# A change to a kernel

A Trainium2 kernel in Tile. Each change is traced through the code before it is run; then its result is given, and at the end why.

## The inputs

From the reference program:

~~~python
kernel_name = 'mk_macaron_d2_jaxref_r8_13ceb9'
~~~

The reference program's inputs, by name, type and shape:

~~~text
L0_attn_x: float32 [8, 256, 128]
L0_attn_w_qkv: float32 [384, 128]
L0_attn_b_qkv: float32 [384]
L0_attn_w_lepe: float32 [128, 1, 3]
L0_attn_b_lepe: float32 [128]
L0_ffn_router_w: float32 [64, 128]
L0_ffn_w_gate: float32 [64, 128, 96]
L0_ffn_w_up: float32 [64, 128, 96]
L0_ffn_w_down: float32 [64, 96, 128]
L0_ffn_ws_gate_up: float32 [128, 192]
L0_ffn_ws_down: float32 [96, 128]
L1_attn_Wq: float32 [128, 1024]
L1_attn_bq: float32 [1024]
L1_attn_Wk: float32 [128, 1024]
L1_attn_Wv: float32 [128, 1024]
L1_attn_Wproj: float32 [1024, 128]
L1_attn_bproj: float32 [128]
L1_attn_Wr: float32 [128, 160]
L1_attn_br: float32 [160]
L1_attn_b_nd: float32 [10, 128]
L1_ffn_Wg: float32 [128, 8]
L1_ffn_bg: float32 [8]
L1_ffn_W1: float32 [8, 128, 512]
L1_ffn_b1: float32 [8, 512]
L1_ffn_W2: float32 [8, 512, 128]
L1_ffn_b2: float32 [8, 128]
~~~

## The kernel

This version passes the check below. Parts that the changes do not touch are left out, as marked.

~~~python
import itertools
import math
from contextlib import ExitStack
import numpy as np
import concourse.bass as bass
import concourse.tile as tile
from concourse import mybir
from concourse._compat import with_exitstack
from concourse.masks import make_identity
F32 = mybir.dt.float32
I32 = mybir.dt.int32
AF = mybir.ActivationFunctionType
ALU = mybir.AluOpType
AX = mybir.AxisListType
PSUM = bass.MemoryType.PSUM
DRAM = bass.MemoryType.DRAM
P = 128
T = 2048
NT = T // P
C = 128
NB0 = 8
N0 = 256
# ... lines 23 to 28 left out
ZW = 512
LARGE = 12582912.0
XW = C + 2 * E0
H1 = 16
DQ = 64
NR = 10
MAXLEN = 128
NEG = -1000000000.0
# ... lines 37 to 43 stand in the diff
        self.turn = 0
        nc = self.nc
        self.const = ctx.enter_context(tc.tile_pool(name="const", bufs=1))
        const = self.const
        self.X = const.tile([P, NT, C], F32, name="X")
# ... lines 49 to 51 left out
        self.I = const.tile([P, P], F32, name="I")
        make_identity(nc, self.I)
        self.eps = const.tile([P, 1], F32, name="eps")
# ... lines 55 to 60 left out
    def layernorm(self, pool, psum, tag, xnT, keep=None):
# ... lines 62 to 68 left out
        rs = pool.tile([P, NT], F32, name="ln_rs")
        nc.scalar.activation(rs, mv[:, :, 1], AF.Sqrt, bias=self.eps)
        nc.vector.reciprocal(rs, rs)
        for q in range(4):
            ps = psum.tile([P, 512], F32, tag=tag, name="ln_ps")
# ... lines 74 to 81 left out
    def load_l0(self, pool):
# ... lines 83 to 102 left out
        w["zero"] = pool.tile([P, ZW], F32, name="zeros0")
# ... lines 104 to 129 left out
        w["same"] = pool.tile([P, 16], F32, name="w_same")
# ... lines 131 to 165 left out
    def _l0_ffn(self, s, rows, y8):
        nc, tc, w = self.nc, self.tc, self.w0
        big = s.enter_context(tc.tile_pool(name="f0_big", bufs=1))
# ... lines 169 to 173 left out
        psx = s.enter_context(tc.tile_pool(name="f0_psx", bufs=2, space=PSUM))
        NS = E0 // 4
        def gathered(n):
            G = pool.tile([P, 2, XW], F32, name="G", bufs=8)
# ... lines 178 to 186 left out
        def turned(n, G):
            pt = psx.tile([P, 2, P], F32, tag="pt", name="ptx")
            for k in range(2):
                nc.tensor.transpose(pt[:, k, :], G[:, k, 0:C], self.I)
            xb = pool.tile([P, 2 * P], F32, name="xb")
# ... lines 192 to 217 left out
        def hidden_T(h):
            pt = psx.tile([F0, 2, P], F32, tag="pth", name="pth")
# ... lines 220 to 224 left out
        def results(n, hT, wc, to):
            py = psx.tile([P, 2, C], F32, tag="py", name="py")
# ... lines 227 to 238 left out
            for k in range(2):
                i = nc.gpsimd.indirect_dma_start(
# ... lines 241 to 244 left out
                    bounds_check=K0 * T - 1,
# ... lines 246 to 248 left out
        def shared(b):
# ... lines 250 to 259 left out
            ps = psx.tile([P, 2, C], F32, tag="py", name="psh")
# ... lines 261 to 268 left out
        turn, hid, hidT = {}, {}, {}
        aside = None
        for n in range(NS + 3):
# ... lines 272 to 282 left out
            if n >= 3:
                _, wc, to = turn.pop(n - 3)
# ... lines 285 to 287 left out
    def l0_lists(self, s, xnT, toki, rows):
        nc, tc, w = self.nc, self.tc, self.w0
        big = s.enter_context(tc.tile_pool(name="l0_big", bufs=1))
# ... lines 291 to 298 left out
        rs = big.tile([P, NT], F32, name="rs")
# ... lines 300 to 303 left out
        upto = big.tile([P, NT, E0], F32, name="upto")
        psum = s.enter_context(tc.tile_pool(name="l0_ps", bufs=2, space=PSUM))
        acc = big.tile([P, 4, P], F32, name="acc")
        def quarter(q):
            cs = slice(4 * q, 4 * q + 4)
            full = [P, 4, E0]
            xg = pool.tile([P, 4, XW], F32, name="xg", bufs=3)
            pt = psum.tile([P, 512], F32, tag="pt", name="pt")
            for k in range(4):
                c = 4 * q + k
                nc.scalar.activation(
# ... lines 315 to 317 left out
                    bias=nb[:, c : c + 1],
# ... lines 319 to 324 left out
            pl = psum.tile(full, F32, tag="pg", name="pl")
# ... lines 326 to 331 left out
            pr = pool.tile(full, F32, name="pr", bufs=3)
# ... lines 333 to 340 left out
            sel = pool.tile(full, F32, name="sel", bufs=3)
# ... lines 342 to 372 left out
            at = pool.tile(full, F32, name="at")
# ... lines 374 to 404 left out
        self.in_turn([quarter(q) for q in range(4)])
        own = big.tile([P, 4, 8, 16], F32, name="own")
        sh = [P, 4, 8, 16]
# ... lines 408 to 413 left out
        pf = psum.tile([P, 512], F32, tag="pt", name="pf")
# ... lines 415 to 431 left out
    def _l0_attn(self, s, y8, y8_next, dr):
        nc, tc, w = self.nc, self.tc, self.w0
        big = s.enter_context(tc.tile_pool(name="a0_big", bufs=1))
        pool = s.enter_context(tc.tile_pool(name="a0", bufs=2))
        psum = s.enter_context(tc.tile_pool(name="a0_ps", bufs=1, space=PSUM))
        scale = 1.0 / math.sqrt(D0)
        def bank(name):
            return psum.tile([P, 512], F32, tag="ps", name=name, bufs=6)
        zero = big.tile([P, ZW], F32, name="zeros")
# ... lines 441 to 445 left out
        ys, lns, xns, xnT = {}, {}, {}, {}
        def load(c):
            ys[c] = pool.tile([P, K0 * C], F32, name="y8b")
# ... lines 449 to 455 left out
        def norm(b):
# ... lines 457 to 463 left out
            rs = pool.tile([P, 2], F32, name="ln_rs")
            nc.scalar.activation(rs, mv[:, :, 1], AF.Sqrt, bias=self.eps)
            lns[b] = mv, rs
        def normed(b):
            mv, rs = lns.pop(b)
            nc.vector.reciprocal(rs, rs)
            xs = self.X[:, 2 * b : 2 * b + 2, :]
            xn = pool.tile([P, 2, C], F32, name="ln_xn")
            for u in range(2):
                nc.vector.tensor_scalar(
                    xn[:, u, :], xs[:, u, :], mv[:, u, 0:1], rs[:, u : u + 1],
                    ALU.subtract, ALU.mult,
                )
            xns[b] = xn
        def normed_T(b):
            xn = xns.pop(b)
            ps = psum.tile([P, 512], F32, tag="pt", name="ln_ps")
# ... lines 481 to 484 left out
        NQ, NV = 2, 3
# ... lines 486 to 496 left out
        def heads_T(qk, which, name):
            dst = pool.tile([P, 4, N0], F32, name=name)
            for u in range(2):
                pt = bank("pth")
# ... lines 501 to 511 left out
        def project(b):
            v1 = V1[b % NV]
            f = pool.tile([P, 2, 3 * C], F32, name="qkv", bufs=1)
            for u in range(2):
                pq = bank("pq")
# ... lines 517 to 528 left out
        def rotate(b):
# ... lines 530 to 532 left out
            sh = [P, 2, 2 * H0, D0 // 2]
            r = Rs[b] = [pool.tile(sh, F32, name=f"rope{i}", bufs=1) for i in range(4)]
            for u in range(2):
                one = sh[:1] + sh[2:]
                cos, sin = (w["rope"][:, k, u, :].unsqueeze(1).to_broadcast(one) for k in range(2))
                x1, x2 = mv[:, u, :, :, 0], mv[:, u, :, :, 1]
                for i, (x, y) in enumerate(((x1, cos), (x2, sin), (x1, sin), (x2, cos))):
                    nc.gpsimd.tensor_tensor(r[i][:, u], x, y, ALU.mult)
        def place(b):
            qk, r = QK[b % NQ], Rs.pop(b)
# ... lines 543 to 546 left out
        def lepe(b):
            pv = psum.tile([P, 512], F32, tag="pt", name="pv")
# ... lines 549 to 565 left out
        def lepe_add(b):
            le, _ = les.pop(b)
            pl = psum.tile([P, 512], F32, tag="pt", name="pl")
# ... lines 569 to 574 left out
        def products(first, second):
            todo, out = [], {}
            for jj in range(2):
                if first is not None:
                    b, i = first
                    h, jp = 2 * i + jj, i % 2
                    ps = out[0, jj] = bank("ps1").rearrange("p (u n) -> p u n", u=2)
                    todo.append((ps, i // 2, 2 * jp + jj, QTs[b], KTs[b], None))
                if second is not None:
                    b, i = second
                    jp = 1 - i % 2
                    ps = out[1, jj] = bank("ps2").rearrange("p (u n) -> p u n", u=2)
# ... lines 587 to 602 left out
        def with_largest(b, g):
            qm = QMs[b, g] = pool.tile([P, N0], F32, name="QM", bufs=4)
            pt = psum.tile([P, 512], F32, tag="pt", name="ptm")
# ... lines 606 to 615 left out
                self._po = psum.tile([P, 2, N0], F32, tag="pa", name="po")
# ... lines 617 to 630 left out
        def finish(b):
            OT = OTs.pop(b)
            for u in range(2):
                pt = psum.tile([P, H0, 32], F32, tag=("pt", "pa")[u], name="ptb")
# ... lines 635 to 642 left out
                at = pool.tile([P, C], F32, name="at")
# ... lines 644 to 677 left out
        LAG = 4
# ... lines 679 to 733 left out
    def load_l1(self, pool):
# ... lines 735 to 754 left out
        w["ones"] = pool.tile([P, P], F32, name="w_ones")
# ... lines 756 to 767 left out
        def count(name, pattern, base, step, shape):
            w[name] = pool.tile(shape, F32, name=f"w_{name}")
            nc.gpsimd.iota(
                w[name],
                pattern,
                base=base,
# ... lines 774 to 790 stand in the diff
            w[key] = pool.tile([P, H1 * DQ], F32, name=f"w_{key}")
            nc.sync.dma_start(w[key], a[src])
            yield
        w["proj"] = pool.tile([P, H1 // 2, C], F32, name="w_proj")
        nc.sync.dma_start(w["proj"], a["L1_attn_Wproj"].rearrange("(k p) c -> p k c", p=P))
        yield
        w["bq"] = pool.tile([P, H1 // 2], F32, name="w_bq")
        nc.sync.dma_start(w["bq"], a["bq_t"])
        w["bproj"] = pool.tile([P, C], F32, name="w_bproj")
        nc.sync.dma_start(w["bproj"], a["L1_attn_bproj"].partition_broadcast(P))
        yield
        w["r"] = pool.tile([P, H1, NR], F32, name="w_r")
        nc.sync.dma_start(w["r"], a["L1_attn_Wr"].rearrange("c (h n) -> c h n", n=NR))
        w["rp"] = pool.tile([P, H1, 32], F32, name="w_rp")
        nc.gpsimd.memset(w["rp"], 0.0)
        nc.gpsimd.tensor_copy(w["rp"][:, :, 0:NR], w["r"])
        w["brp"] = pool.tile([P, 4], F32, name="w_brp")
        nc.gpsimd.memset(w["brp"], 0.0)
        w["bnd"] = pool.tile([P, MAXLEN], F32, name="w_bnd")
        nc.gpsimd.memset(w["bnd"], 0.0)
        for j in range(4):
            r = slice(32 * j, 32 * j + NR)
            yield
            nc.sync.dma_start(w["bnd"][r, :], a["b_nd_r"])
            for g in range(4):
                at = (4 * (g % 2) + j) * NR
                nc.sync.dma_start(
                    w["brp"][r, g : g + 1], a["br_t"][at : at + NR, g // 2 : g // 2 + 1]
                )
    def l1_fill(self, dr, neg, zero):
        nc = self.nc
        for row in dr["bias"]:
            for t in itertools.chain(*row):
                nc.sync.dma_start(
                    bass.AP(t.tensor, t.offset, [[2 * P, P], [2 * P * P, 4], [1, P]]),
# ... lines 826 to 843 stand in the diff
            y = pool.tile([P, G, K0, C], F32, name="y8g")
# ... lines 845 to 854 stand in the diff
            eng.tensor_tensor(X[:, 2:4], X[:, 2:4], y[:, 2:4, 0, :], ALU.add)
            nc.vector.tensor_tensor(X[:, 0:2], X[:, 0:2], ps, ALU.add)
        XS = pool.tile([P, G, XR], F32, name="XS")
        st = pool.tile([P, G, 6], F32, name="rt_st")
        mv = pool.tile([P, G, 2], F32, name="rt_mv")
        for g in range(G):
            nc.vector.bn_stats(st[:, g, :], X[:, g, :])
        for g in range(G):
            nc.vector.bn_aggr(mv[:, g, :], st[:, g, :])
        rs = pool.tile([P, G], F32, name="rt_rs")
        nc.scalar.activation(rs, mv[:, :, 1], AF.Sqrt, bias=self.eps)
        yield
        nc.vector.reciprocal(rs, rs)
# ... lines 868 to 874 stand in the diff
                nc.scalar.activation(
                    xn, X[:, g, :], AF.Identity, bias=nb[:, g : g + 1], scale=rs[:, g : g + 1]
                )
            else:
                nc.vector.tensor_scalar(
                    xn, X[:, g, :], mv[:, g, 0:1], rs[:, g : g + 1], ALU.subtract, ALU.mult
                )
            nc.tensor.transpose(pt[:, g * P : (g + 1) * P], xn, self.I)
# ... lines 883 to 889 stand in the diff
        nc.vector.tensor_tensor(lg, pl, w["bg"].unsqueeze(1).to_broadcast(full), ALU.add)
        m = pool.tile([P, G], F32, name="rt_m")
        nc.vector.tensor_reduce(m, lg, AX.X, ALU.max)
        pr = pool.tile(full, F32, name="rt_pr")
        nc.vector.tensor_tensor(pr, lg, m.unsqueeze(2).to_broadcast(full), ALU.subtract)
        nc.scalar.activation(pr, pr, AF.Exp)
        sh = [P, G, E1, E1]
        gt = pool.tile(sh, F32, name="rt_gt", bufs=1)
        eq = pool.tile(sh, F32, name="rt_eq", bufs=1)
        other = lg.unsqueeze(2).to_broadcast(sh)
        own = lg.unsqueeze(3).to_broadcast(sh)
        nc.vector.tensor_tensor(eq, other, own, ALU.is_equal)
        nc.vector.tensor_tensor(gt, other, own, ALU.is_gt)
        nc.vector.tensor_tensor(eq, eq, w["low"].unsqueeze(1).to_broadcast(sh), ALU.mult)
        nc.vector.tensor_tensor(gt, gt, eq, ALU.add)
        rank = pool.tile(full, F32, name="rt_rank")
        nc.vector.tensor_reduce(rank, gt, AX.X, ALU.add)
        sel = pool.tile(full, F32, name="rt_sel")
        nc.vector.tensor_scalar(sel, rank, 1.5, None, ALU.is_lt)
# ... lines 909 to 918 stand in the diff
        sm = pool.tile([P, G], F32, name="rt_sm")
        nc.vector.tensor_reduce(sm, pr, AX.X, ALU.add)
        nc.vector.tensor_tensor(pr, sel, pr, ALU.mult)
        nc.vector.tensor_reduce(m, pr, AX.X, ALU.add)
        nc.vector.scalar_tensor_tensor(m, sm, 1e-9, m, ALU.mult, ALU.add)
        nc.vector.reciprocal(m, m)
        nc.vector.scalar_tensor_tensor(
            XS[:, :, C : C + E1], pr, 0.5, m.unsqueeze(2).to_broadcast(full), ALU.mult, ALU.mult
        )
        nc.vector.tensor_tensor(
            XS[:, :, C + E1 : XR],
            rank,
            w["t2"][:, c0 : c0 + G].unsqueeze(2).to_broadcast(full),
            ALU.add,
        )
        one = pool.tile([P, G, 2, E1], F32, name="rt_one")
        for k in range(2):
            nc.vector.tensor_scalar(one[:, :, k, :], rank, float(k), None, ALU.is_equal)
        to = pool.tile(full, F32, name="rt_to")
        nc.vector.tensor_tensor(to, pf, w["row0"].unsqueeze(1).to_broadcast(full), ALU.add)
        nc.vector.tensor_tensor(
            one, one, to.unsqueeze(2).to_broadcast([P, G, 2, E1]), ALU.mult
        )
        at = pool.tile([P, G, 2], F32, name="rt_at")
        nc.vector.tensor_reduce(at, one, AX.X, ALU.add)
        ati = pool.tile([P, G, 2], I32, name="rt_ati")
        nc.vector.tensor_copy(ati, at)
# ... lines 946 to 966 stand in the diff
    def apart(self, inst, group):
# ... lines 968 to 982 stand in the diff
        nb = big.tile([P, E1], F32, name="nb")
        nc.vector.tensor_reduce(nb, nj, AX.X, ALU.add)
        ends = big.tile([P, E1], F32, name="ends")
        up = big.tile([P, E1, E1], F32, name="up")
        nc.vector.tensor_tensor(up, w["upto"], nb.unsqueeze(1).to_broadcast([P, E1, E1]), ALU.mult)
        nc.vector.tensor_reduce(ends, up, AX.X, ALU.add)
        past = big.tile([P, NBLK, E1 + 1], F32, name="past")
        nc.vector.memset(past[:, :, 0:1], 1.0)
        sh = [P, NBLK, E1]
        nc.vector.tensor_tensor(
            past[:, :, 1:],
            w["blk"].unsqueeze(2).to_broadcast(sh),
            ends.unsqueeze(1).to_broadcast(sh),
            ALU.is_ge,
        )
        tmp = big.tile(sh, F32, name="tmp")
        num = big.tile([P, 3, NBLK], F32, name="num")
        nc.vector.tensor_reduce(num[:, 0, :], past[:, :, 1:], AX.X, ALU.add)
        nc.vector.tensor_scalar(num[:, 0, :], num[:, 0, :], float(E1 - 1), None, ALU.min)
        nc.vector.tensor_tensor(tmp, past[:, :, 1:], nb.unsqueeze(1).to_broadcast(sh), ALU.mult)
        first = big.tile([P, NBLK], F32, name="first")
        nc.vector.tensor_reduce(first, tmp, AX.X, ALU.add)
        j = big.tile([P, NBLK], F32, name="j")
        nc.vector.tensor_tensor(j, w["blk"], first, ALU.subtract)
# ... lines 1007 to 1033 stand in the diff
                ints[0:1, which, i : i + k],
                engines=[engine],
                min_val=0,
                max_val=top,
                skip_runtime_bounds_check_because="counted from the blocks above, and clamped",
            )
            return vals
        SP, PE = mybir.EngineType.SP, mybir.EngineType.PE
        STEP = 8
        es, rs, ws = {}, {}, {}
        def weights(i):
# ... lines 1045 to 1051 stand in the diff
            )
            b1 = pool.tile([P, KF], F32, name="b1b", bufs=4)
            nc.sync.dma_start(
                b1, self.a["b1_t"][:, bass.ds(es[i], 1), :].rearrange("p e k -> p (e k)")
            )
# ... lines 1057 to 1066 stand in the diff
            own = pool.tile([P, 2, E1], F32, name="e_own")
            nc.vector.tensor_tensor(
                own,
                xb[:, C:XR].rearrange("p (k e) -> p k e", k=2),
                is_[:, i, :].unsqueeze(1).to_broadcast([P, 2, E1]),
                ALU.mult,
            )
            wv = pool.tile([P, 2], F32, name="e_wv", bufs=6)
            nc.vector.tensor_reduce(wv, own, AX.X, ALU.add)
            to = pool.tile([P, 1], I32, name="e_to", bufs=6)
            nc.vector.tensor_tensor(to, wv[:, 1:2], bad[:, i : i + 1], ALU.add)
# ... lines 1078 to 1103 stand in the diff
                    h[:, k, :],
                    w["2"][:, k * C :][:, bass.ds(ws[i], C)],
                    start=(k == 0),
                    stop=(k == KF - 1),
                )
# ... lines 1109 to 1122 stand in the diff
        last = None
        for i in range(NBLK + 1):
            if i + 3 < NBLK:
                ww[i + 3] = weights(i + 3)
                got[i + 3] = rows(i + 3)
            if i > 2:
                next(loads, None)
            if i + 1 < NBLK:
                tr[i + 1] = turned(i + 1, got.pop(i + 1))
            if i < NBLK:
                xT, wv, to = tr.pop(i)
                h = hidden(i, xT, *ww.pop(i))
# ... lines 1135 to 1175 stand in the diff
            X = self.X[:, 4 * q : 4 * q + 4, :]
            st = pool.tile([P, 4, 6], F32, name="ln_st")
            mv = pool.tile([P, 4, 2], F32, name="ln_mv")
            for k in range(4):
                nc.vector.bn_stats(st[:, k, :], X[:, k, :])
            for k in range(4):
                nc.vector.bn_aggr(mv[:, k, :], st[:, k, :])
            rs = pool.tile([P, 4], F32, name="ln_rs")
            nc.scalar.activation(rs, mv[:, :, 1], AF.Sqrt, bias=self.eps)
# ... lines 1185 to 1191 stand in the diff
                    xn, X[:, k, :], AF.Identity, bias=nb[:, k : k + 1], scale=rs[:, k : k + 1]
                )
                nc.tensor.transpose(ps[:, k * P : (k + 1) * P], xn, self.I)
            self.evac(0, xnT[:, q * 512 : (q + 1) * 512], ps)
# ... lines 1196 to 1202 stand in the diff
                            pr[32 * j : 32 * j + 32, i, :],
                            w["rp"][:, 4 * (2 * k + i) + j, :],
                            xnT[:, b * N0 : (b + 1) * N0],
                            start=True,
                            stop=True,
                        )
                gs = slice(2 * k, 2 * k + 2)
                nc.vector.tensor_tensor(
                    RT[:, gs, :], pr, w["brp"][:, gs].unsqueeze(2).to_broadcast([P, 2, N0]), ALU.add
# ... lines 1212 to 1219 stand in the diff
                        pg[j][:, g * P : (g + 1) * P],
                        RT[32 * j : 32 * j + 32, g, u * P : (u + 1) * P],
                        w["bnd"][32 * j : 32 * j + 32, :],
                        start=True,
                        stop=True,
                    )
            ESv = ES.rearrange("p (g j) d -> p j g d", j=4)
            for j in range(4):
                self.evac(j, ESv[:, j], pg[j].rearrange("p (g d) -> p g d", g=NQ))
            for g in range(NQ):
                t = gdram[b % 2][u][g]
                nc.sync.dma_start(
                    bass.AP(t.tensor, t.offset + P, [[2 * P, P], [2 * P * P, 4], [1, P]]),
                    ES[:, 4 * g : 4 * g + 4, :],
# ... lines 1234 to 1240 stand in the diff
                nc.sync.dma_start(
                    EX[:, :, cut],
                    bass.AP(t.tensor, at, [[2 * P - 1, P], [2 * P * P, 4], [1, (1 + u) * P]]),
                )
            return EX
        def queries(n):
            b, q = n // NQ, n % NQ
            xs = xnT[:, b * N0 : (b + 1) * N0]
# ... lines 1249 to 1255 stand in the diff
                        pq[:, i, :], w[key][:, hc * P : (hc + 1) * P], xs, start=True, stop=True
                    )
                if key == "k":
                    nc.scalar.copy(dst, pq)
                else:
                    for i in range(2):
                        hc = 2 * q + i
                        nc.vector.tensor_scalar(
                            dst[:, i, :], pq[:, i, :], w["bq"][:, hc : hc + 1], 0.125, ALU.add, ALU.mult
                        )
                out.append(dst)
            return out
        Vs = {}
        def values(n):
            b, u, m = n // 4, (n % 4) // 2, n % 2
# ... lines 1271 to 1277 stand in the diff
            self.evac(1, Vs[b][:, u, m * 512 : (m + 1) * 512], pv)
# ... lines 1279 to 1285 stand in the diff
                        out[2 * i + u, k] = ps[u][:, k * P : (1 + 2 * k) * P]
                        nc.tensor.matmul(
                            out[2 * i + u, k],
# ... lines 1289 to 1294 left out
        cuts = (slice(0, P), slice(P, 3 * P))
        def softmax(pss, EX):
# ... lines 1297 to 1299 left out
            for i in range(4):
                for k, cut in enumerate(cuts):
# ... lines 1302 to 1311 left out
                    nc.scalar.activation(
# ... lines 1313 to 1315 left out
                        bias=nm[:, i, k : k + 1],
# ... lines 1317 to 1319 left out
            for h in range(2):
                nc.vector.reciprocal(sm[:, 2 * h : 2 * h + 2, :], sm[:, 2 * h : 2 * h + 2, :])
                for i in (2 * h, 2 * h + 1):
                    for k, cut in enumerate(cuts):
                        eng = nc.vector if i % 2 else nc.gpsimd
                        eng.tensor_scalar(
                            L[:, i, cut], L[:, i, cut], sm[:, i, k : k + 1], None, ALU.mult
# ... lines 1327 to 1333 stand in the diff
                )
            self.evac(i, PT[:, i, :], pt[:, 0 : 3 * P])
        def weighted(n, PT, AT):
# ... lines 1337 to 1343 stand in the diff
                    nc.tensor.matmul(
                        pa[64 * u : 64 * u + 64, :],
                        V[:, 0, h * DQ : (h + 1) * DQ],
                        PT[:, 2 * i + u, 0:N0],
# ... lines 1348 to 1350 left out
                for u in range(2):
                    h = 2 * hc + u
                    nc.tensor.matmul(
                        pa[64 * u : 64 * u + 64, P:N0],
                        V[:, 1, h * DQ : (h + 1) * DQ],
                        PT[:, 2 * i + u, N0 : 3 * P],
                        start=False,
                        stop=True,
# ... lines 1359 to 1365 stand in the diff
                        pj[:, u, :],
                        AT[:, hc, u * P : (u + 1) * P],
                        w["proj"][:, hc, :],
                        start=(hc == 0),
                        stop=(hc == H1 // 2 - 1),
                    )
            xs = self.X[:, 2 * b : 2 * b + 2, :]
            o = pool.tile([P, 2, C], F32, name="o1")
            nc.vector.tensor_tensor(
# ... lines 1375 to 1397 stand in the diff
            m = n - LAG
            if n < N:
                pss = scores(*qk)
                if n + AHEAD < N:
                    EXs[n + AHEAD] = by_key(n + AHEAD)
# ... lines 1403 to 1407 left out
            if n < N:
                Ls[n] = softmax(pss, EXs.pop(n))
                if n + 1 < N:
                    qk = queries(n + 1)
# ... lines 1412 to 1414 left out
            if n + 2 < N:
                values(n + 2)
            if b + 2 < NB0:
                if q == 0:
                    RT = distances(b + 2)
                elif q < 3:
                    biases(b + 2, q - 1, RT)
            if m >= 0:
                if m % NQ == 0:
                    AT = pool.tile([P, H1 // 2, N0], F32, name="AT", bufs=1)
                weighted(m, PT, AT)
# ... lines 1426 to 1438 stand in the diff
    net = Net(ctx, tc, a, out)
    dram = ctx.enter_context(tc.tile_pool(name="dram", bufs=1, space=DRAM))
    rows = dram.tile([T + 1, XW], F32, name="rows")
    dr = {
        "bias": [
            [
                [dram.tile([4 * P, 2 * P], F32, name=f"bias{k}{u}{q}") for q in range(H1 // 4)]
                for u in range(2)
# ... lines 1447 to 1454 stand in the diff
        pool = s.enter_context(tc.tile_pool(name="w0", bufs=1))
        net.load_l0(pool)
        none = net.const.tile([1, XW], F32, name="none")
        nc.vector.memset(none, 0.0)
        nc.vector.memset(none[:, C + E0 :], 1.0e6)
        nc.scalar.dma_start(rows[T : T + 1, :], none)
        experts = net.load_experts(pool)
        for _ in itertools.chain(itertools.islice(experts, 2), net.clear(y8[0], net.w0["zero"]), experts):
            pass
# ... lines 1464 to 1478 stand in the diff
    "L1_attn_Wq", "L1_attn_Wk", "L1_attn_Wv", "L1_attn_Wproj", "L1_attn_bproj", "L1_attn_Wr",
    "L1_ffn_Wg", "L1_ffn_bg", "L1_ffn_W1", "L1_ffn_W2", "L1_ffn_b2",
]
def _rope_tables():
    div = np.exp(np.arange(0, D0, 2, dtype=np.float32) * np.float32(-np.log(10000.0) / D0))
    ang = np.arange(N0, dtype=np.float32)[:, None] * div.astype(np.float32)
    t = np.stack([np.cos(ang), np.sin(ang)]).astype(np.float32)
    return t.reshape(2, 2, P, D0 // 2).transpose(2, 0, 1, 3)
def kernel(**inputs):
# ... lines 1488 to 1491 left out
    arrays["router_t"] = inputs["L0_ffn_router_w"].T
# ... lines 1493 to 1511 left out
~~~

## The check

Each version is built for the chip and then run in the instruction-level simulator with its race detector on. The run must end, and the outputs must be finite and agree with the reference within bounds. A version can fail by a data race, a semaphore race, a deadlock, NaN or inf, wrong values, a read of memory that it has not written, or a refusal by the build. The simulator fills memory that was never written with NaN and refuses most reads of bytes that still belong to an earlier tile. Tile gives a tile its slot at its first write; tiles of one tag take their slots in the order in which the code first writes them, while other ready work may be reordered; a deadlock over slots is found when the kernel is built. The race detector takes semaphore waits and drains, with what follows from them, as order. Queue order serves between TensorE's matmuls and transposes, except in the row-tile case below; on another engine it does not order a compute instruction's write after an earlier compute instruction's read, whatever the distance. It also counts as data races, when nothing orders them, two engines on one PSUM bank and 32-partition quadrant, reads included; two matmuls from different row tiles of one tiling mode into one bank and quadrant; and two Pool instructions in which different Q7 cores both read or both write the same 16 partitions, the cores being counted from each operand's start partition. A wait on an engine's compute instruction covers its earlier compute instructions. Most reads of SBUF or PSUM bytes last written under another tensor's name are refused, padding included.

## Change 1, to the kernel above

~~~diff
--- before.py
+++ after.py
@@ -37,7 +37,8 @@
 E1 = 8
 FF = 512
 XR = C + 2 * E1
-NBLK = 2 * T // P + E1 - 1
+T2 = T // 2
+NBLK = 2 * T2 // P + E1 - 1
 class Net:
     def __init__(self, ctx, tc, a, out):
         self.tc, self.nc, self.a, self.out = tc, tc.nc, a, out
@@ -774,17 +775,20 @@
                 channel_multiplier=step,
                 allow_small_or_imprecise_dtypes=True,
             )
-        count("t2", [[2 * P, NT]], 0, 2, [P, NT])
-        count("row0", [[T, E1]], 0, 0, [P, E1])
-        count("tens", [[P, T // P]], 0, 0, [P, T // P])
+        count("t2", [[0, 2], [2 * P, NT // 2]], 0, 2, [P, NT])
+        count("row0", [[T2, E1]], 0, 0, [P, E1])
+        count("tens", [[P, T2 // P]], 0, 0, [P, T2 // P])
         count("blk", [[1, NBLK]], 0, 0, [P, NBLK])
         count("own", [[1, 1]], 0, 1, [P, 1])
         w["2"] = pool.tile([P, E1 * FF // P * C], F32, name="w_2")
-        nc.sync.dma_start(
-            w["2"].rearrange("p (e k c) -> p e k c", e=E1, k=FF // P),
-            a["L1_ffn_W2"].rearrange("e (k p) c -> p e k c", p=P),
+        w["none"] = pool.tile([P, E1], F32, name="w_none")
+        nc.gpsimd.memset(w["none"], 0.0)
+        self.w1 = w
+    def load_w2(self):
+        self.nc.sync.dma_start(
+            self.w1["2"].rearrange("p (e k c) -> p e k c", e=E1, k=FF // P),
+            self.a["L1_ffn_W2"].rearrange("e (k p) c -> p e k c", p=P),
         )
-        self.w1 = w
     def load_l1_attn(self, pool):
         nc, a, w = self.nc, self.a, self.w1
         for key, src in (("q", "L1_attn_Wq"), ("k", "L1_attn_Wk"), ("v", "L1_attn_Wv")):
@@ -826,18 +830,19 @@
                     neg.unsqueeze(1).to_broadcast([P, 4, P]),
                 )
                 yield
-        for e in range(E1):
-            nc.sync.dma_start(
-                dr["x1"][e * T : (e + 1) * T].rearrange("(k p) x -> p k x", p=P),
-                zero[:, 0:XR].unsqueeze(1).to_broadcast([P, T // P, XR]),
-            )
-            yield
-    def l1_begin(self, pool):
-        self.upto = pool.tile([P, E1], F32, name="upto1", bufs=2)
-        self.nc.vector.memset(self.upto, 0.0)
-    def l1_route(self, cs, pool, psum, ta, tb, dr, y8=None):
+        for x in dr["x1"]:
+            for e in range(E1 // 2):
+                nc.sync.dma_start(
+                    x[2 * e * T2 : 2 * (e + 1) * T2].rearrange("(k p) x -> p k x", p=P),
+                    zero[:, 0:XR].unsqueeze(1).to_broadcast([P, 2 * T2 // P, XR]),
+                )
+                yield
+    def l1_route(self, cs, pool, dr, y8=None):
         nc, tc, w = self.nc, self.tc, self.w1
         G, c0 = len(cs), cs[0]
+        half = c0 // (NT // 2)
+        if c0 % (NT // 2) == 0:
+            self.upto[half] = w["none"]
         full = [P, G, E1]
         X = self.X[:, c0 : c0 + G, :]
         if y8 is not None:
@@ -845,10 +850,12 @@
             yv = y8.rearrange("(c p k) d -> p c k d", p=P, k=K0)
             for g in range(G):
                 nc.sync.dma_start(y[:, g], yv[:, c0 + g])
-            ps = psum.tile([P, 2, C], F32, tag=ta, name="y8s")
+            if c0 + G == NT // 2:
+                self.load_w2()
+            ps = self.bank("ps", "y8s", [2, C])
             for k in range(K0):
                 nc.tensor.matmul(ps, self.I, y[:, 0:2, k, :], start=(k == 0), stop=(k == K0 - 1))
-            eng = nc.gpsimd if c0 else nc.vector
+            eng = nc.gpsimd if c0 == G else nc.vector
             for k in (4, 2, 1):
                 ys = y[:, 2:4, 0:k, :]
                 eng.tensor_tensor(ys, ys, y[:, 2:4, k : 2 * k, :], ALU.add)
@@ -868,7 +875,7 @@
         if y8 is not None:
             nb = pool.tile([P, G], F32, name="rt_nb")
             nc.vector.scalar_tensor_tensor(nb, mv[:, :, 0], -1.0, rs, ALU.mult, ALU.mult)
-        pt = psum.tile([P, 512], F32, tag=ta, name="rt_t")
+        pt = self.bank("pt", "rt_t")
         for g in range(G):
             xn = XS[:, g, 0:C]
             if y8 is not None:
@@ -883,7 +890,7 @@
         xT = pool.tile([P, G * P], F32, name="rt_xT")
         nc.scalar.copy(xT, pt[:, 0 : G * P])
         yield
-        pl = psum.tile([P, G, E1], F32, tag=tb, name="rt_l")
+        pl = self.bank("pa", "rt_l", [G, E1])
         for g in range(G):
             nc.tensor.matmul(pl[:, g, :], xT[:, g * P : (g + 1) * P], w["g"], start=True, stop=True)
         lg = pool.tile(full, F32, name="rt_lg")
@@ -909,10 +916,10 @@
         upto = pool.tile(full, F32, name="rt_upto")
         for g in range(G):
             nc.vector.tensor_tensor(
-                upto[:, g, :], upto[:, g - 1, :] if g else self.upto, sel[:, g, :], ALU.add
-            )
-        self.upto = upto[:, G - 1, :]
-        pf = psum.tile(full, F32, tag=tb, name="rt_f")
+                upto[:, g, :], upto[:, g - 1, :] if g else self.upto[half], sel[:, g, :], ALU.add
+            )
+        self.upto[half] = upto[:, G - 1, :]
+        pf = self.bank("pa", "rt_f", [G, E1])
         nc.tensor.matmul(pf, w["notless"], sel, start=True, stop=False)
         nc.tensor.matmul(pf, w["ones"], upto, start=False, stop=True)
         yield
@@ -946,21 +953,21 @@
         for g in range(G):
             for k in range(2):
                 i = nc.gpsimd.indirect_dma_start(
-                    out=dr["x1"][:, :],
+                    out=dr["x1"][half][:, :],
                     out_offset=bass.IndirectOffsetOnAxis(ap=ati[:, g, k : k + 1], axis=0),
                     in_=XS[:, g, :],
                     in_offset=None,
-                    bounds_check=E1 * T - 1,
+                    bounds_check=E1 * T2 - 1,
                     oob_is_err=False,
                 )
-                self.apart(i, "x1")
-        pw = psum.tile([P, 512], F32, tag=ta, name="rt_w")
+                self.apart(i, f"x1{half}")
+        pw = self.bank("pt", "rt_w")
         for g in range(G):
             nc.tensor.transpose(pw[0:E1, g * P : (g + 1) * P], XS[:, g, C : C + E1], self.I)
         wT = pool.tile([E1, G * P], F32, name="rt_wT")
         nc.scalar.copy(wT, pw[0:E1, 0 : G * P])
         yield
-        pb = psum.tile([P, G, C], F32, tag=tb, name="rt_b")
+        pb = self.bank("pa", "rt_b", [G, C])
         for g in range(G):
             nc.tensor.matmul(pb[:, g, :], wT[:, g * P : (g + 1) * P], w["b2"], start=True, stop=True)
         nc.vector.tensor_tensor(X, X, pb, ALU.add)
@@ -968,15 +975,15 @@
         key = f"{group}{self.turn}"
         self.tc.declare_no_dep(inst.ins, group=key, reason="rows are distinct")
         self.tc.add_to_no_dep_group(key, inst.ins)
-    def l1_tables(self, psum, tag):
+    def l1_tables(self, half):
         nc, w, big = self.nc, self.w1, self.tables
         KF = FF // P
-        pn = psum.tile([P, E1], F32, tag=tag, name="pn")
-        nc.tensor.matmul(pn, w["ones"], self.upto, start=True, stop=True)
+        pn = self.bank("pa", "pn", [E1])
+        nc.tensor.matmul(pn, w["ones"], self.upto[half], start=True, stop=True)
         n = big.tile([P, E1], F32, name="n")
         nc.vector.tensor_copy(n, pn)
-        nj = big.tile([P, E1, T // P], F32, name="nj")
-        sh = [P, E1, T // P]
+        nj = big.tile([P, E1, T2 // P], F32, name="nj")
+        sh = [P, E1, T2 // P]
         nc.vector.tensor_tensor(
             nj, n.unsqueeze(2).to_broadcast(sh), w["tens"].unsqueeze(1).to_broadcast(sh), ALU.is_gt
         )
@@ -1007,27 +1014,22 @@
         nc.vector.tensor_scalar(j, j, float(P), None, ALU.mult)
         nc.vector.tensor_scalar(num[:, 2, :], num[:, 0, :], float(KF * C), None, ALU.mult)
         nc.vector.scalar_tensor_tensor(
-            num[:, 1, :], num[:, 0, :], float(T), j, ALU.mult, ALU.add
+            num[:, 1, :], num[:, 0, :], float(T2), j, ALU.mult, ALU.add
         )
-        ints = big.tile([1, 3, NBLK], I32, name="ints")
+        ints = big.tile([1, 3, NBLK], I32, name=f"ints{half}")
         nc.vector.tensor_copy(ints, num[0:1])
-        is_ = big.tile(sh, F32, name="is_")
+        is_ = big.tile(sh, F32, name=f"is_{half}")
         nc.vector.tensor_tensor(is_, past[:, :, 0:E1], past[:, :, 1:], ALU.subtract)
-        bad = big.tile([P, NBLK], F32, name="bad")
+        bad = big.tile([P, NBLK], F32, name=f"bad{half}")
         nc.vector.tensor_tensor(tmp, is_, n.unsqueeze(1).to_broadcast(sh), ALU.mult)
         nc.vector.tensor_reduce(bad, tmp, AX.X, ALU.add)
         nc.vector.tensor_tensor(bad, bad, j, ALU.subtract)
         nc.vector.tensor_scalar(bad, bad, w["own"], 1.0e6, ALU.is_le, ALU.mult)
         return ints, is_, bad
-    def l1_experts(self, dr, tables, loads, out=None):
-        with ExitStack() as s:
-            self._l1_experts(s, dr, tables, loads, out)
-    def _l1_experts(self, s, dr, tables, loads, out):
+    def l1_experts(self, half, pool, dr, tables, loads, out=None):
         nc, w = self.nc, self.w1
         ints, is_, bad = tables
-        big = s.enter_context(self.tc.tile_pool(name="e1_big", bufs=1))
-        pool = s.enter_context(self.tc.tile_pool(name="e1", bufs=3))
-        psum = s.enter_context(self.tc.tile_pool(name="e1_ps", bufs=2, space=PSUM))
+        x1, y1 = dr["x1"][half], dr["y1"][half]
         KF = FF // P
         def numbers(which, engine, i, k, top):
             _, vals = nc.values_load_multi_w_load_instructions(
@@ -1045,7 +1047,7 @@
             if i % STEP == 0:
                 k = min(STEP, NBLK - i)
                 es.update(zip(range(i, i + k), numbers(0, SP, i, k, E1 - 1)))
-                rs.update(zip(range(i, i + k), numbers(1, SP, i, k, E1 * T - P)))
+                rs.update(zip(range(i, i + k), numbers(1, SP, i, k, E1 * T2 - P)))
             w1 = pool.tile([P, FF], F32, name="w1b", bufs=4)
             nc.sync.dma_start(
                 w1, self.a["L1_ffn_W1"][bass.ds(es[i], 1)].rearrange("e p f -> p (e f)")
@@ -1057,10 +1059,10 @@
             return w1, b1
         def rows(i):
             xb = pool.tile([P, XR], F32, name="xb", bufs=4)
-            nc.sync.dma_start(xb, dr["x1"][bass.ds(rs[i], P), :])
+            nc.sync.dma_start(xb, x1[bass.ds(rs[i], P), :])
             return xb
         def turned(i, xb):
-            pt = psum.tile([P, P], F32, tag="pt", name="e_t")
+            pt = self.bank("pt", "e_t", [P])
             nc.tensor.transpose(pt, xb[:, 0:C], self.I)
             xT = pool.tile([P, P], F32, name="e_xT")
             nc.scalar.copy(xT, pt)
@@ -1078,26 +1080,21 @@
             return xT, wv, to
         def hidden(i, xT, w1, b1):
             h = pool.tile([P, KF, P], F32, name="e_h")
-            for half in range(2):
-                ph = psum.tile([P, 2, P], F32, tag=f"ph{half}", name="e_ph")
-                for kk in range(2):
-                    k = 2 * half + kk
-                    nc.tensor.matmul(
-                        ph[:, kk, :], w1[:, k * P : (k + 1) * P], xT, start=True, stop=True
-                    )
-                for kk in range(2):
-                    k = 2 * half + kk
-                    bias = b1[:, k : k + 1]
-                    if half:
-                        nc.vector.tensor_scalar(h[:, k, :], ph[:, kk, :], bias, 0.0, ALU.add, ALU.max)
-                    else:
-                        nc.scalar.activation(h[:, k, :], ph[:, kk, :], AF.Relu, bias=bias)
+            ph = self.bank("ps", "e_ph", [KF, P])
+            for k in range(KF):
+                nc.tensor.matmul(ph[:, k, :], w1[:, k * P : (k + 1) * P], xT, start=True, stop=True)
+            for k in range(KF):
+                bias = b1[:, k : k + 1]
+                if k % 2:
+                    nc.vector.tensor_scalar(h[:, k, :], ph[:, k, :], bias, 0.0, ALU.add, ALU.max)
+                else:
+                    nc.scalar.activation(h[:, k, :], ph[:, k, :], AF.Relu, bias=bias)
             return h
         def second(i, h, wv, to):
             if i % STEP == 0:
                 k = min(STEP, NBLK - i)
                 ws.update(zip(range(i, i + k), numbers(2, PE, i, k, (E1 - 1) * KF * C)))
-            py = psum.tile([P, C], F32, tag="py", name="e_py")
+            py = self.bank("pa", "e_py", [C])
             for k in range(KF):
                 nc.tensor.matmul(
                     py,
@@ -1109,14 +1106,14 @@
             y = pool.tile([P, C], F32, name="e_y", bufs=4)
             nc.vector.tensor_scalar(y, py, wv[:, 0:1], None, ALU.mult)
             i = nc.gpsimd.indirect_dma_start(
-                out=dr["y1"][:, :],
+                out=y1[:, :],
                 out_offset=bass.IndirectOffsetOnAxis(ap=to, axis=0),
                 in_=y,
                 in_offset=None,
-                bounds_check=2 * T - 1,
+                bounds_check=2 * T2 - 1,
                 oob_is_err=False,
             )
-            self.apart(i, "y1")
+            self.apart(i, f"y1{half}")
         ww = {i: weights(i) for i in range(3)}
         got = {i: rows(i) for i in range(3)}
         tr = {0: turned(0, got.pop(0))}
@@ -1135,41 +1132,51 @@
             if last is not None:
                 second(*last)
             last = (i, h, wv, to)
-        ys = dr["y1"].rearrange("(c p k) d -> p c k d", p=P, k=2)
+        ys = y1.rearrange("(c p k) d -> p c k d", p=P, k=2)
         for q in range(4):
-            cs = slice(4 * q, 4 * q + 4)
-            yb = big.tile([P, 4, 2, C], F32, name="yb", bufs=4)
-            nc.sync.dma_start(yb, ys[:, cs])
+            cs = slice(8 * half + 2 * q, 8 * half + 2 * q + 2)
+            yb = pool.tile([P, 2, 2, C], F32, name="yb")
+            nc.sync.dma_start(yb, ys[:, 2 * q : 2 * q + 2])
             for k in range(2):
                 nc.vector.tensor_tensor(self.X[:, cs, :], self.X[:, cs, :], yb[:, :, k, :], ALU.add)
             if out is not None:
                 nc.scalar.dma_start(out[:, cs, :], self.X[:, cs, :])
-        self.turn += 1
-    def l1_ffn_route(self, dr, y8):
+    def bank(self, tag, name, shape=(512,)):
+        bufs = {"ps": 4, "pt": 2, "pa": 2}[tag]
+        return self.psum.tile([P, *shape], F32, tag=tag, name=name, bufs=bufs)
+    def l1(self, dr, y8, out):
+        tc = self.tc
         with ExitStack() as s:
-            pool = s.enter_context(self.tc.tile_pool(name="r1", bufs=4))
-            psum = s.enter_context(self.tc.tile_pool(name="r1_ps", bufs=4, space=PSUM))
-            groups = [
-                self.l1_route(range(4 * q, 4 * q + 4), pool, psum, "a", "b", dr, y8)
-                for q in range(4)
-            ]
-            self.in_turn(groups)
-            self.first_tables = self.l1_tables(psum, "a")
+            enter = s.enter_context
+            self.psum = enter(tc.tile_pool(name="l1_ps", bufs=1, space=PSUM))
+            self.load_l1(enter(tc.tile_pool(name="w1", bufs=1)))
+            self.tables = enter(tc.tile_pool(name="tables", bufs=1))
+            pool = enter(tc.tile_pool(name="e1", bufs=3))
+            self.upto = {}
+            with tc.tile_pool(name="r1", bufs=4) as routing:
+                tables = []
+                for half in range(2):
+                    cs = range(8 * half, 8 * half + 8, 4)
+                    self.in_turn([self.l1_route(range(c, c + 4), routing, dr, y8) for c in cs])
+                    tables.append(self.l1_tables(half))
+            loads = self.load_l1_attn(enter(tc.tile_pool(name="w1a", bufs=1)))
+            self.l1_experts(0, pool, dr, tables[0], loads)
+            self.turn += 1
+            with ExitStack() as s2:
+                tables = self.l1_attn(s2, dr, lambda: self.l1_experts(1, pool, dr, tables[1], loads))
+                for half in range(2):
+                    self.l1_experts(half, pool, dr, tables[half], loads, out)
     @staticmethod
     def in_turn(groups):
         for n in range(len(groups) + 8):
             for i, g in enumerate(groups):
                 if i <= n:
                     next(g, None)
-    def l1_attn(self, dr):
-        with ExitStack() as s:
-            self._l1_attn(s, dr)
-    def _l1_attn(self, s, dr):
+    def l1_attn(self, s, dr, others):
         nc, tc, w = self.nc, self.tc, self.w1
         gdram = dr["bias"]
         big = s.enter_context(tc.tile_pool(name="a1_big", bufs=1))
         pool = s.enter_context(tc.tile_pool(name="a1", bufs=2))
-        psum = s.enter_context(tc.tile_pool(name="a1_ps", bufs=2, space=PSUM))
         xnT = big.tile([P, T], F32, name="a1_xnT")
         NQ = H1 // 4
         def normed(q):
@@ -1185,7 +1192,7 @@
             nc.vector.reciprocal(rs, rs)
             nb = pool.tile([P, 4], F32, name="ln_nb")
             nc.vector.scalar_tensor_tensor(nb, mv[:, :, 0], -1.0, rs, ALU.mult, ALU.mult)
-            ps = psum.tile([P, 512], F32, tag="pt", name="ln_ps")
+            ps = self.bank("pt", "ln_ps")
             for k in range(4):
                 xn = pool.tile([P, C], F32, name="ln_xn", bufs=4)
                 nc.scalar.activation(
@@ -1196,7 +1203,7 @@
         def distances(b):
             RT = pool.tile([P, NQ, N0], F32, name="RT", bufs=2)
             for k in range(NQ // 2):
-                pr = psum.tile([P, 2, N0], F32, tag="pa", name="pr")
+                pr = self.bank("pa", "pr", [2, N0])
                 for i in range(2):
                     for j in range(4):
                         nc.tensor.matmul(
@@ -1212,8 +1219,8 @@
                 )
             return RT
         def biases(b, u, RT):
-            ES = pool.tile([P, H1, P], F32, name="ES", bufs=2)
-            pg = [psum.tile([P, 512], F32, tag="ps", name="pg", bufs=4) for _ in range(4)]
+            ES = pool.tile([P, H1, P], F32, name="ES", bufs=1)
+            pg = [self.bank("ps", "pg") for _ in range(4)]
             for g in range(NQ):
                 for j in range(4):
                     nc.tensor.matmul(
@@ -1234,7 +1241,7 @@
                 )
         def by_key(n):
             b, q = n // NQ, n % NQ
-            EX = pool.tile([P, 4, 3 * P], F32, name="EX", bufs=6)
+            EX = pool.tile([P, 4, 3 * P], F32, name="EX", bufs=4)
             for u, cut in ((0, slice(0, P)), (1, slice(P, 3 * P))):
                 t = gdram[b % 2][u][q]
                 at = t.offset + (2 - u) * P - 1
@@ -1249,7 +1256,7 @@
             out = []
             for key in ("q", "k"):
                 dst = pool.tile([P, 2, N0], F32, name=key.upper() + "T1")
-                pq = psum.tile([P, 2, N0], F32, tag="ps", name="pq1", bufs=4)
+                pq = self.bank("ps", "pq1", [2, N0])
                 for i in range(2):
                     hc = 2 * q + i
                     nc.tensor.matmul(
@@ -1271,7 +1278,7 @@
             if n % 4 == 0:
                 Vs[b] = pool.tile([P, 2, H1 * DQ], F32, name="V1")
             at = b * N0 + u * P
-            pv = psum.tile([P, 512], F32, tag="ps", name="pv1", bufs=4)
+            pv = self.bank("ps", "pv1")
             nc.tensor.matmul(
                 pv, xnT[:, at : at + P], w["v"][:, m * 512 : (m + 1) * 512], start=True, stop=True
             )
@@ -1279,7 +1286,7 @@
         def scores(QT, KT):
             out = {}
             for i in range(2):
-                ps = [psum.tile([P, 512], F32, tag="ps", name="ps_s", bufs=4) for _ in range(2)]
+                ps = [self.bank("ps", "ps_s") for _ in range(2)]
                 for k in range(2):
                     for u in range(2):
                         r = slice(64 * u, 64 * u + 64)
@@ -1327,7 +1334,7 @@
                         )
             return L
         def turned(i, L, PT):
-            pt = psum.tile([P, 512], F32, tag="pt", name="pt1")
+            pt = self.bank("pt", "pt1")
             for k in range(3):
                 nc.tensor.transpose(
                     pt[:, k * P : (k + 1) * P], L[:, i, k * P : (k + 1) * P], self.I
@@ -1337,7 +1344,7 @@
             b, q = n // NQ, n % NQ
             V = Vs[b]
             for i in range(2):
-                pa = psum.tile([P, N0], F32, tag="pa", name="pa1")
+                pa = self.bank("pa", "pa1", [N0])
                 hc = 2 * q + i
                 for u in range(2):
                     h = 2 * hc + u
@@ -1359,7 +1366,7 @@
                     )
                 nc.scalar.copy(AT[:, hc, :], pa)
         def output(b, AT):
-            pj = psum.tile([P, 2, C], F32, tag="pa", name="pj")
+            pj = self.bank("pa", "pj", [2, C])
             for u in range(2):
                 for hc in range(H1 // 2):
                     nc.tensor.matmul(
@@ -1375,23 +1382,25 @@
                 o, pj, w["bproj"].unsqueeze(1).to_broadcast([P, 2, C]), ALU.add
             )
             nc.gpsimd.tensor_tensor(xs, xs, o, ALU.add)
-        AHEAD = 5
+        AHEAD = 3
         LAG = 2
         N = NQ * NB0
-        for q in range(4):
+        normed(0)
+        for b in range(2):
+            RT = distances(b)
+            for u in range(2):
+                biases(b, u, RT)
+        EXs = {n: by_key(n) for n in range(AHEAD)}
+        qk = queries(0)
+        for n in range(2):
+            values(n)
+        normed(1)
+        others()
+        self.turn += 1
+        for q in range(2, 4):
             normed(q)
-            if q == 0:
-                for b in range(2):
-                    RT = distances(b)
-                    for u in range(2):
-                        biases(b, u, RT)
-                EXs = {n: by_key(n) for n in range(AHEAD)}
-                qk = queries(0)
-                for n in range(2):
-                    values(n)
         Ls = {}
         AT = None
-        self.l1_begin(self.const)
         routes = []
         for n in range(N + LAG):
             b, q = n // NQ, n % NQ
@@ -1426,13 +1435,13 @@
                 if m % NQ == NQ - 1:
                     c = 2 * (m // NQ)
                     output(m // NQ, AT)
-                    routes.append(self.l1_route(range(c, c + 2), pool, psum, "pt", "pa", dr))
+                    routes.append(self.l1_route(range(c, c + 2), pool, dr))
             for r in routes:
                 next(r, None)
         for _ in range(8):
             for r in routes:
                 next(r, None)
-        self.second_tables = self.l1_tables(psum, "pt")
+        return [self.l1_tables(half) for half in range(2)]
 @with_exitstack
 def kernel_body(ctx: ExitStack, tc: tile.TileContext, a, out):
     nc = tc.nc
@@ -1447,8 +1456,8 @@
             ]
             for k in range(2)
         ],
-        "x1": dram.tile([E1 * T, XR], F32, name="x1"),
-        "y1": dram.tile([2 * T, C], F32, name="y1"),
+        "x1": [dram.tile([E1 * T2, XR], F32, name=f"x1{k}") for k in range(2)],
+        "y1": [dram.tile([2 * T2, C], F32, name=f"y1{k}") for k in range(2)],
     }
     y8 = [dram.tile([K0 * T, C], F32, name=f"y8{k}") for k in range(2)]
     with ExitStack() as s:
@@ -1464,15 +1473,7 @@
         net.l0_ffn(rows, y8[0])
         net.l0_attn(y8[0], y8[1], dr)
         net.l0_ffn(rows, y8[1])
-    with ExitStack() as s:
-        net.load_l1(s.enter_context(tc.tile_pool(name="w1", bufs=1)))
-        net.tables = s.enter_context(tc.tile_pool(name="tables", bufs=1))
-        net.l1_begin(net.const)
-        net.l1_ffn_route(dr, y8[1])
-        loads = net.load_l1_attn(s.enter_context(tc.tile_pool(name="w1a", bufs=1)))
-        net.l1_experts(dr, net.first_tables, loads)
-        net.l1_attn(dr)
-        net.l1_experts(dr, net.second_tables, loads, out.rearrange("b (u p) c -> p (b u) c", p=P))
+    net.l1(dr, y8[1], out.rearrange("b (u p) c -> p (b u) c", p=P))
 _INS = [
     "L0_attn_x", "L0_attn_b_qkv", "L0_attn_w_lepe", "L0_attn_b_lepe",
     "L0_ffn_w_gate", "L0_ffn_w_up", "L0_ffn_w_down", "L0_ffn_ws_gate_up", "L0_ffn_ws_down",
~~~

### Trace

1. The hunks in order.
- Constants: `T2 = 1024`, and `NBLK` = 2*1024/128+7 = 23 (was 39).
- `load_l1`: `t2`, `row0` and `tens` are re-based. There is a new tile `w["none"]`, and the `w["2"]` load moves into `load_w2`.
- `l1_fill`: zeroes two `x1` tensors, four DMAs each. `l1_begin` is gone.
- `l1_route`: `self.upto` becomes a dict by half, PSUM comes from `self.bank`, and the scatter goes to `dr["x1"][half]` with bound 8191.
- `l1_tables(half)`: `pn` moves to tag `pa`. `ints`, `is_` and `bad` are named by half.
- `l1_experts`: per half, one `e_ph` bank, and shared pool `e1`.
- `bank` and `l1`: one PSUM pool with tags ps 4, pt 2, pa 2.
- `l1_attn`: banks renamed, ES bufs 1, EX bufs 4, `AHEAD = 3`. `others()` runs between `normed(1)` and `normed(2)`, and both table sets are built at the end.
- `kernel_body`: `x1` and `y1` are lists, and one call to `net.l1` replaces the block.

2. Indices. `count("t2", [[0, 2], [2 * P, NT // 2]], 0, 2, [P, NT])` gives 16 values per partition, 2p+256*(c mod 8). Chunk 0 gives 2p, chunk 7 gives 1792+2p, and chunk 8 gives 2p again. With k at most 1 the top is 1792+254+1 = 2047, which is `2 * T2 - 1`. The reader `"(c p k) d -> p c k d"` on 2048 rows has c = 8, and `ys[:, 2 * q : 2 * q + 2]` meets X chunks `8 * half + 2 * q`. These agree. Expert e starts at e*1024, the last row of expert 7 is 8191, and `num[:, 1, :]` uses `float(T2)`. The block origin bound `E1 * T2 - P` agrees.

3. Fill. `x[2 * e * T2 : 2 * (e + 1) * T2]` with e = 0 covers rows 0..2047 and e = 3 covers 6144..8191, as [P,16,XR] each. All 8192 rows are written. There are eight yields, as before.

4. Is `w["2"]` written before it is read? `load_w2` runs where `c0 + G == NT // 2`, so at c0 = 4 with y8 given, once. `self.w1 = w` is set in `load_l1` before that, and `second` reads it only in `l1_experts`, later in the code. That closes.

5. Are the attention weights all loaded before `l1_attn`? The generator yields three times for q/k/v, then proj, then bproj, then four times in the loop, so ten `next` calls finish it. `l1_experts(0, ...)` runs i = 0..23 and calls `next(loads, None)` for i = 3..23, which is 21 calls. All tiles are written before `distances(0)`.

6. PSUM. 4+2+2 = 8 banks. Each shape is at most 2 KiB: `[KF, P]` is 512 fp32 and `[2, N0]` is 512. `e_ph` is now read by ScalarE and VectorE in one bank. Both are accesses of one tile, so Tile orders the two engines there, and the closing line is `ph = self.bank("ps", "e_ph", [KF, P])`.

7. Names in bufs=1 pool `tables`. Do `ints0` and `ints1` share a slot? The passing `rope{i}` tiles, four alive at once under `bufs=1`, show that the given name separates slots. The third call rewrites `ints0` after `l1_experts(0)` has read it, and the fourth rewrites `ints1` after `others()`. No later first write holds up an earlier reader.

8. EX and the early attention start. Before `others()` EX 0, 1, 2 are live. At n = 0 `by_key(3)` takes the fourth slot, `softmax` consumes EX 0, and n = 1 can reuse that slot. At n = 28, `by_key(31)` is the last. Four slots suffice. For ES with one buffer, each `biases` call writes and stores its own tile and nothing later reads it.

9. X across `others()`. `normed(0)` and `normed(1)` read chunks 0..7, which half 0's experts have finished. `l1_experts(1, ...)` writes chunks 8..15, and `normed(2)` and `normed(3)` follow. Tracked accesses of X order these.

10. No-dep groups. The keys are `x1{half}{turn}` and `y1{half}{turn}`. The first routes use turn 0, if the left-out layer-0 lines leave it at its initial value. `self.turn += 1` follows experts 0 and `others()`, so attention's routes use a turn two higher. No key mixes two passes over one tensor.

11. Lifetime of `self.upto[half]`, first use. In the first routing pass the tile comes from `routing` with bufs 4: group c0 = 0, group c0 = 4, then `tables.append(self.l1_tables(half))` at once. In all there are four `rt_upto` tiles over the two halves, so no slot is reused.

12. Lifetime in attention. `routes.append(self.l1_route(range(c, c + 2), pool, dr))` takes `rt_upto` from pool `a1`, whose default is bufs=2. The tile call `upto = pool.tile(full, F32, name="rt_upto")` gives no bufs. Routes 0..7 have c = 0, 2, .., 14.
- Routes 0..3 are half 0. Route 3 (c = 6) leaves `self.upto[0] = upto[:, G - 1, :]`, a view of tile U3.
- Route 4 (c = 8) has `c0 % (NT // 2) == 0`, so `self.upto[1] = w["none"]`. It writes U4 and leaves `self.upto[1]` in it.
- Route 5 (c = 10) writes U5 from `self.upto[1]`, which is U4.

When is U3 last read? Not by route 4. It is read by `nc.tensor.matmul(pn, w["ones"], self.upto[half], ...)` for half 0, which stands in `return [self.l1_tables(half) for half in range(2)]`, after the whole loop. So U3 stays held until then.

13. Can U5 get a slot? There are two slots. U3 is held for the `pn` matmul. U4 is held because route 5's first add reads it while writing U5. U5 needs a third slot, whichever physical slot each tile took. So U5 waits for U3's release, which waits for `pn` of half 0.

14. Can `pn` run ahead of route 5? `pn = self.bank("pa", "pn", [E1])` is of tag `pa`. Route 5's `pf = self.bank("pa", "rt_f", [G, E1])` is earlier in the code in the same tag, and tiles of one tag are first written in code order. The first `pf` matmul (`w["notless"]`, `sel`) can write, but `nc.tensor.matmul(pf, w["ones"], upto, ...)` needs U5, so that bank is never released. Even if one `pa` slot remains, route 5's `rt_b`, later `pa1`, `pj` and the routes 6 and 7 tiles all stand before `pn`, and route 6's `rt_f` needs a slot too. `rt_b` of route 5 depends on `XS[:, g, C : C + E1]`, not on `upto`, so it may pass. Route 6's and 7's `rt_f` tiles then hold banks whose closing matmul needs U6 and U7, which chain on U5. Two `pa` banks are exhausted before `pn`. The wait is a cycle: U5 waits for U3's release, that for `pn`, that for a `pa` slot held by `rt_f`, that for U5.

15. In the old code a single running `self.upto` was handed from route to route, so each tile died when the next route had read it, and only the last was read by the tables. The new split at c0 = 8 is what leaves U3 alive past two successors.

16. SBUF space: pools shrink (EX by 12 KiB, ES by 8 KiB) while `e1` stays open beside attention. The left-out lines keep the total from being formed.

17. Weighing. Indices, fills, weights, PSUM count and group keys hold. The one certain fault is the slot cycle over `rt_upto` and `pa`, independent of schedule and found when the kernel is built. A space refusal is a lesser possibility. The forecast is a deadlock.

Verdict before the run: it deadlocks (chance of passing: 4 in 100).

### Result

The version deadlocked.

~~~text
DeadlockException: Deadlock detected!
Tile past_12384 (needed by I-12385, InstMemset from kernel.py::997) is waiting for a slot of tag 'past' (without tag= or offset=, a tile's tag is its name) of pool 'tables' (bufs=1); all of that tag's slots are held by past_12348.
Tile rt_upto_11682 (needed by I-11683, InstTensorTensor from kernel.py::918) is waiting for a slot of tag 'rt_upto' (without tag= or offset=, a tile's tag is its name) of pool 'a1' (bufs=2); all of that tag's slots are held by rt_upto_10667, rt_upto_11214.
Tile pa1_12150 (needed by I-12151, InstMatmult from kernel.py::1351) is waiting for a slot of tag 'pa' of pool 'l1_ps' (bufs=2); all of that tag's slots are held by rt_f_11685, rt_f_12126.
If the tiles on a line above must be live at the same time, raise bufs= for their tag or give some of them another tag.
  line 1509, in kernel: with tile.TileContext(nc) as tc:
~~~

## Trying a fix

Steps 12 to 14 found it: rt_upto_11682 is U5, and rt_upto_10667 and rt_upto_11214 are U3 and U4, filling a1's bufs=2. Splitting `self.upto` by half keeps U3 until `pn`; pa1_12150 and past_12384 wait behind. A third slot is needed; four keeps r1's count.

~~~diff
--- before.py
+++ after.py
@@ -914,5 +914,5 @@
         sel = pool.tile(full, F32, name="rt_sel")
         nc.vector.tensor_scalar(sel, rank, 1.5, None, ALU.is_lt)
-        upto = pool.tile(full, F32, name="rt_upto")
+        upto = pool.tile(full, F32, name="rt_upto", bufs=4)
         for g in range(G):
             nc.vector.tensor_tensor(
~~~

U3 keeps one slot while U4 to U7 chain through the other three, so every `rt_f` gets its closing matmul and frees its `pa` bank before `pn`. The r1 pool already had four slots. In a1 two more tiles of [P, 2, 8] cost 128 bytes per partition. The risk is a space refusal, or a race or wrong value in the rearranged passes that the deadlock hid; the printed lines show none. Chance of passing: 77 in 100.

The patched version passed the check.

The run confirms that the slot cycle is gone and shows no further fault behind it; it does not separate three slots from four, and the patched version was not run on a chip. The patch cures the fault for the check and keeps the whole change, both table builds at the end included. It gives up only the space of two small tiles per partition in `a1`.

## Why change 1 failed

Tiles of one tag may be alive together only up to bufs, and a tile stays alive until its last use in the code. The limit here is the default of pool `a1`. Before the change one running `self.upto` was replaced by each route, so the next route's first add and the route's own `pf` matmul ended a tile's life, and the tables read only the last one.

On a chip. The build stops while the instructions are being ordered, so no program exists and nothing reaches a chip.

The trace in hindsight. Steps 12 to 14 decided it, and the forecast of a deadlock held.

Step 14 is false in a detail: "Route 6's and 7's `rt_f` tiles then hold banks". Tag `pa` has two slots, and the message shows both held by `rt_f` tiles, the first numbered right after the waiting `rt_upto`, so they are likely routes 5 and 6. Route 7 is appended only at n = 33 and holds none.

Step 10's "The first routes use turn 0" rests on left-out layer-0 lines. Beyond the initial `self.turn = 0`, only the increments between the passes of layer 1 are printed, and they keep the keys apart.

Step 16's doubt about space is settled by the patched version, which was built with the same pools and slightly more space in `a1`.

To carry over. When a running value is split into parts and all parts are read after the loop, count the tiles of its tag that must be alive at once before that final read, and compare with bufs. Here these are the held part, the tile being written and the tile it is computed from. Later tiles that have already been released do not count. Check also whether the reader itself needs a slot that the blocked tiles hold.
